# A change to a kernel

A Trainium2 kernel in raw Bass. Each change is traced through the code before it is run; then its result is given, and at the end why.

## The inputs

From the reference program:

~~~python
kernel_name = 'mk_vit_tower_d1_tok_img768_r4_592249'
~~~

The reference program's inputs, by name, type and shape:

~~~text
x: float32 [8, 3, 64, 64]
L0_tok_W0: float32 [64, 48]
L0_tok_b0: float32 [64]
L0_tok_W1: float32 [64, 192]
L0_tok_b1: float32 [64]
L0_tok_W2: float32 [64, 768]
L0_tok_b2: float32 [64]
L0_tok_Wf: float32 [192, 192]
L0_tok_bf: float32 [192]
L0_tok_idx0: int32 [4096]
L0_tok_idx1: int32 [1024]
L0_tok_idx2: int32 [256]
L0_attn_W_qkv: float32 [192, 576]
L0_attn_W_out: float32 [192, 192]
L0_attn_b_out: float32 [192]
L0_ffn_norm_scale: float32 [192]
L0_ffn_gate_w: float32 [16, 192]
L0_ffn_gate_b: float32 [16]
L0_ffn_mlp1_w: float32 [16, 768, 192]
L0_ffn_mlp1_b: float32 [16, 768]
L0_ffn_mlp2_w: float32 [16, 192, 384]
L0_ffn_mlp2_b: float32 [16, 192]
~~~

## The kernel

This version passes the check below. Parts that the changes do not touch are left out, as marked.

~~~python
import numpy as np
import concourse.bass as bass
from concourse import mybir
from contextlib import ExitStack
F32 = mybir.dt.float32
F16 = mybir.dt.float16
I32 = mybir.dt.int32
U32 = mybir.dt.uint32
ALU = mybir.AluOpType
ACT = mybir.ActivationFunctionType
AX = mybir.AxisListType
P = 128
NB, NTOK, D = 8, 256, 192
NT = NB * NTOK // P
ROWS = NB * NTOK
D1 = D - P
EMB, GP, CH = 64, 16, 3
HD = 16
NH, NH0 = D // HD, P // HD
HW = HD + 1
ND0 = NH0 * HW
NDW = NH * HW
QW = 2 * P
NE, TOPK, HID = 16, 4, 384
QT = ROWS // P
TILES = ROWS * TOPK // P + NE - 1
STEPS = TILES
RING = 8
ROWC = D1 + 3
CAP = ROWS + P
# ... lines 31 to 36 stand in the diff
SQ = 2.0 ** 9
LN_EPS, RMS_EPS, ATT_EPS = 1e-5, 1e-5, 1e-6
LIMIT, ALPHA = 7.0, 1.702
SIGMAX = float(1.0 / (1.0 + np.exp(-np.float64(LIMIT * ALPHA))))
MAGIC = 1597463007.0
K3 = float(np.sqrt(0.375))
def build(nc, x0, x1, x2, idx, w0t, w1t, w2t, wft, bcol, wqk, wo, gw, gb, m1a, m1c, m2, b2, sraw,
          c32, c16, p1, p2, pads, out):
    with ExitStack() as ctx:
        def sb(name, shape, dt=F32):
            return ctx.enter_context(nc.sbuf_tensor(name, shape, dt))
        def sem(name):
            return ctx.enter_context(nc.semaphore(name))
        xs = nc.dram_tensor("xs", [NE * CAP + P, ROWW], F32, kind="Internal").ap()
        acc_odd = nc.dram_tensor("acc_odd", [ROWS + P, D], F32, kind="Internal").ap()
        W1s = sb("W1s", [P, NE, 4, 2 * HID], F16)
        W2s = sb("W2s", [P, NE, 2, HC * D], F16)
        C32 = sb("C32", [P, 128 + ND0 + 16 + 2 + NE])
        C16 = sb("C16", [P, 128 * 3 + ND0 + 2 * NE], F16)
# ... lines 56 to 61 left out
        ident16, ustrict, ones16 = C16[:, 0:128], C16[:, 128:256], C16[:, 256:384]
        den16 = C16[:, 384:384 + ND0]
        base16 = C16[:, 384 + ND0:384 + ND0 + 2 * NE]
        idx_sb = sb("idx_sb", [P, 42 + NT], I32)
# ... lines 66 to 71 left out
        WQK16 = sb("WQK16", [P, 4, QW + 2 * D], F16)
        GW = sb("GW", [P, 2, NE])
        GS = sb("GS", [P, 2, NE])
        GS16 = sb("GS16", [P, 4, NE], F16)
# ... lines 76 to 78 left out
        h_all = sb("h_all", [P, NT, D])
# ... lines 80 to 82 left out
        def carve(shape, dt=F32, parts=P):
            n = 1
            for k in shape:
                n *= k
            words = n if dt != F16 else n // 2
            a = mark[0]
            mark[0] += words
            assert mark[0] <= RW, mark[0]
            v = R[0:parts, a:a + words]
            if dt != F32:
                v = v.bitcast(dt)
            if len(shape) == 1:
                return v
            names = "abcde"[:len(shape)]
            return v.rearrange("p (" + " ".join(names) + ") -> p " + " ".join(names),
                               **{names[k]: shape[k] for k in range(len(shape))})
# ... lines 99 to 135 left out
        bst, mv, mv2 = carve([NT, 6]), carve([NT, 2]), carve([NT, 2])
        rs1, ve1 = carve([NT]), carve([NT])
        nw, nmr = carve([NT]), carve([NT])
        vv, rr = carve([2, 2, 2]), carve([2, 2, 2])
        nw2 = carve([2, 3, 4])
        hn, hr = carve([2, D]), carve([2, 2, 2 * D], F16)
        tail = mark[0]
        hnT = carve([2, 3, 256], F16)
        ek, rk, phk = carve([2, D]), carve([2, D]), carve([2, 2, D])
        vx = carve([2, 2, NDW])
        eq, rq, phq = carve([2 * 256]), carve([2 * 256]), carve([2, 256])
        kvm = carve([NDW])
        assert mark[0] <= RW - 2 * ROWS
        rowb = carve([BUFS, 2, ROWW])
        rows = rowb.rearrange("p s t n -> p (s t n)").bitcast(F16).rearrange("p (s t n) -> p s t n", s=BUFS, t=2)
        att, zz = carve([2, D]), carve([2, 2 * NH])
        attT = carve([2, 256])
        tp = carve([2, D])
        g_all = carve([NT, NE])
        ys, combT = carve([2, D]), carve([2 * P], parts=NE)
# ... lines 156 to 164 stand in the diff
        mark[0] = 4 * D
        Ct, Cb = carve([2, 3, P], F16), carve([2, P], F16, parts=67)
        sg, lin, uu, av = (carve([2, HID]) for _ in range(4))
        ah, al = carve([2, HID], F16), carve([2, HID], F16)
        yv = carve([4, D])
        tab = sb("tab", [1, 2, P], I32)
        prow = sb("prow", [1, NE], I32)
        Grw = carve([RING * ROWW])
        Gr = Grw.bitcast(F16).rearrange("p (s n) -> p s n", s=RING)
        Gr32 = Grw.rearrange("p (s n) -> p s n", s=RING)
        pairs = [ctx.enter_context(nc.psum_tensor(f"pair{k}", [P, 2, 512], F32)) for k in range(4)]
        bank = [pairs[(k + 1) // 2 % 4][:, (k + 1) % 2, :] for k in range(8)]
        kvb = pairs[1]
        hntb = bank[0][:, 0:384].bitcast(F16)
        tptb = bank[7][:, 0:384].bitcast(F16)
        l1pair = [pairs[3], pairs[2]]
        l0bank = [bank[2], bank[7]]
        trs = [bank[0][:, 0:256].bitcast(F16), bank[7][:, 0:256].bitcast(F16)]
        s_c = sem("s_consts_loaded"); s_idx = sem("s_idx_loaded"); s_lw = sem("s_level_weights_loaded")
        s_aw = sem("s_attention_weights_loaded")
        s_raw = [sem(f"s_expert_loaded{e}") for e in range(NE)]
        s_dup = sem("s_high_tails_doubled")
        s_sr = sem("s_scales_ready"); s_hi = sem("s_high_parts"); s_lo = sem("s_low_parts");
        s_g2 = sem("s_level2_gathered"); s_g1 = sem("s_level1_gathered"); s_g0 = [sem(f"s_level0_gathered{k}") for k in range(2)]
        s_by = sem("s_by_batch"); s_x = sem("s_level_matmul"); s_xe = sem("s_level_copied_by_vector"); s_xa = sem("s_level_copied_by_scalar")
        s_ms = sem("s_constants_set")
        s_h = sem("s_h_matmul"); s_he = sem("s_h_copied")
        s_dv = sem("s_vector_chain")
        s_fs = sem("s_first_statistics"); s_hn = sem("s_hn"); s_hh = sem("s_hn_high"); s_hr = sem("s_hn_rows"); s_hnt = sem("s_hn_transposed"); s_hnte = sem("s_hnT_copied")
        s_kv = sem("s_kv"); s_q = sem("s_q"); s_ke = sem("s_k_parts"); s_qe = sem("s_q_parts")
        s_phk = sem("s_phi_k"); s_phq = sem("s_phi_q")
        s_stt = sem("s_state"); s_kvm = sem("s_state_masked"); s_nd = sem("s_num_den"); s_atr = sem("s_att_rows"); s_att_t = sem("s_att_transposed")
        s_att = sem("s_attT_copied"); s_o = sem("s_attention_out"); s_h2 = sem("s_h2")
        s_tp = sem("s_tp"); s_th = sem("s_high_rows"); s_tpt = sem("s_tp_transposed"); s_tpte = sem("s_tpT_copied")
        s_ga = sem("s_gate"); s_row = sem("s_rows_ready")
        s_z = sem("s_zero_rows"); s_zd = sem("s_zeros_stored"); s_cT = sem("s_comb_transposed"); s_cc = sem("s_combT_copied")
        s_b2 = sem("s_second_bias"); s_ys = sem("s_second_bias_copied"); s_yd = [sem(f"s_second_bias_stored{k}") for k in range(2)]
# ... lines 202 to 209 stand in the diff
        s_gr = [sem(f"s_tile_loaded{k}") for k in range(RING)]
        s_tr = sem("s_tile_transposed"); s_tc = sem("s_tile_copied"); s_l1 = sem("s_hidden"); s_sg = sem("s_sigmoid")
        s_lin = sem("s_linear_clipped"); s_u = sem("s_gated"); s_a = sem("s_a"); s_at = sem("s_a_transposed"); s_ahi = sem("s_a_high"); s_alo = sem("s_a_low")
        s_l2 = sem("s_y"); s_y = sem("s_y_weighted"); s_sc = [sem(f"s_scattered{k}") for k in range(2)]
        s_fin = sem("s_final")
        block = ctx.enter_context(nc.Block())
# ... lines 216 to 221 stand in the diff
            for e in experts:
                a = eng.value_load(prow[0:1, e:e + 1], min_val=0, max_val=NE * CAP - P)
                eng.dma_start(xs[bass.ds(a, P), :], pads).then_inc(s_pad, 16)
        @block.sync
        def _(sp):
            sp.dma_start(idx_sb[:, :], idx).then_inc(s_idx, 16)
            sp.dma_start(C32[:, :], c32).then_inc(s_c, 16)
            sp.dma_start(C16[:, :], c16).then_inc(s_c, 16)
            sp.dma_start(srow_raw[:, :], sraw).then_inc(s_c, 16)
            def load_expert(e):
                a, c, d = raw(e)
                sp.dma_start(a, m1a[e, :, :]).then_inc(s_raw[e], 16)
                sp.dma_start(c[0:D1, :], m1c[e, 0:D1, :]).then_inc(s_raw[e], 16)
                sp.dma_start(c[D1:ROWC, :], m1c[e, D1:ROWC, :]).then_inc(s_raw[e], 16)
                sp.dma_start(d, m2[e, :, :]).then_inc(s_raw[e], 16)
            for e in range(NE - 3):
                load_expert(e)
            sp.dma_start(WQK, wqk.rearrange("(k p) n -> p k n", p=P)).then_inc(s_aw, 16)
            sp.dma_start(GW[:, :, :], gw.rearrange("(k p) n -> p k n", p=P)).then_inc(s_aw, 16)
            sp.dma_start(GB[:, :], gb).then_inc(s_aw, 16)
            sp.dma_start(WO[:, 0, :], wo[0:P, :]).then_inc(s_aw, 16)
            sp.dma_start(WO[0:D1 + 1, 1, :], wo[P:D + 1, :]).then_inc(s_aw, 16)
            load_expert(NE - 3)
            load_expert(NE - 2)
            sp.wait_ge(s_by, 2)
            sp.wait_ge(s_x, 6)
            load_expert(NE - 1)
            sp.wait_ge(s_lo, NE)
            sp.dma_start(W1s[D1:P, :, 2, :], W1s[0:D1, :, 2, :]).then_inc(s_dup, 16)
            sp.wait_ge(s_z, 1)
            sp.dma_start(acc_odd[ROWS:ROWS + P, :], lz[:, :]).then_inc(s_zd, 16)
            sp.dma_start(out[ROWS:ROWS + P, :], lz[:, :]).then_inc(s_zd, 16)
            sp.dma_start(xs[NE * CAP:NE * CAP + P, :], pads).then_inc(s_pad, 16)
            ov = out[0:ROWS, :].rearrange("(t p) n -> p t n", p=P)
            av_odd = acc_odd[0:ROWS, :].rearrange("(t p) n -> p t n", p=P)
            def store_bias(b):
                sp.wait_ge(s_ys, b + 1)
                sp.dma_start(av_odd[:, 2 * b:2 * b + 2, :], ys).then_inc(s_yd[b % 2], 16)
            for b in range(NB):
                sp.wait_ge(s_base, b + 1)
                sp.dma_start(ov[:, 2 * b:2 * b + 2, :], h_all[:, 2 * b:2 * b + 2, :]).then_inc(s_based, 16)
                if b >= 2:
                    store_bias(b - 2)
            store_pads(sp, range(0, NE // 2))
            store_bias(NB - 2)
# ... lines 267 to 274 stand in the diff
                    sp.wait_ge(s_sc[t % 2], 16 * ((t - RING) // 2 + 1))
                sp.dma_start(Gr32[:, t % RING, :], xs[bass.ds(off, P), :]).then_inc(s_gr[t % RING], 16)
        @block.gpsimd
        def _(po):
            po.memset(lz[:, :], 0.0).then_inc(s_z, 1)
            po.wait_ge(s_z, 1)
            po.memset(CT1[D1:D1 + 1, :], 1.0).then_inc(s_ms, 1)
            po.wait_ge(s_ms, 1)
            po.wait_ge(s_idx, 16)
            def take(dst, src, col, s):
                po.indirect_dma_start(out=dst, out_offset=None, in_=src,
                                      in_offset=bass.IndirectOffsetOnAxis(ap=idx_sb[:, col:col + 1], axis=0)).then_inc(s, 16)
            for j in range(2):
                take(G2w[:, 384 * j:384 * (j + 1)], x2, 40 + j, s_g2)
            for j in range(8):
                take(G1w[:, 96 * j:96 * (j + 1)], x1, 32 + j, s_g1)
            for k in range(2):
                for j in range(16):
                    q = 16 * k + j
                    take(G0w[:, 24 * q:24 * (q + 1)], x0, q, s_g0[k])
            po.wait_ge(s_h, 1)
            po.wait_ge(s_lo, NE)
            po.memset(vx[:, :, :, :], 1.0).then_inc(s_ms, 1)
            po.wait_ge(s_ms, 2)
# ... lines 299 to 327 stand in the diff
                po.wait_ge(s_yd[k], 16 * NB // 2)
            po.wait_ge(s_based, 16 * NB)
            for t in range(STEPS):
                po.wait_ge(s_y, t + 1)
                wait(po, s_sc[t % 2], 16 * (t // 2))
                li = Gr32[:, t % RING, D + NE:D + NE + 1].bitcast(I32)
                po.indirect_dma_start(out=(out, acc_odd)[t % 2], out_offset=bass.IndirectOffsetOnAxis(ap=li, axis=0),
                                      in_=yv[:, t % 4, :], in_offset=None, compute_op=ALU.add).then_inc(s_sc[t % 2], 16)
            for k in range(2):
                po.wait_ge(s_sc[k], 16 * ((STEPS + 1 - k) // 2))
            po.dma_start(out[0:ROWS, :], acc_odd[0:ROWS, :], accum_op=ALU.add, max_dma_last_dim=4096).then_inc(s_fin, 16)
            po.wait_ge(s_fin, 16)
        chain = {}
        def link(eng, ins):
            chain["n"] = chain.get("n", 0) + 1
            ins.then_inc(s_dv, 1)
            eng.wait_ge(s_dv, chain["n"])
        @block.vector
        def _(ve):
            ve.wait_ge(s_c, NCONST)
            ve.tensor_scalar(srow[:, :], srow_raw[:, 0:3], S1, None, ALU.mult).then_inc(s_sr, 1)
            ve.wait_ge(s_sr, 1)
            def low(e):
                a, c, d = raw(e)
                ve.wait_ge(s_hi, e + 1)
                ve.scalar_tensor_tensor(out=W1s[:, e, 1, :], in0=a, scalar=srow[:, 0:1],
                                        in1=W1s[:, e, 0, :], op0=ALU.mult, op1=ALU.subtract)
                ve.scalar_tensor_tensor(out=W1s[0:ROWC, e, 3, :], in0=c, scalar=srow[0:ROWC, 1:2],
                                        in1=W1s[0:ROWC, e, 2, :], op0=ALU.mult, op1=ALU.subtract)
                ve.scalar_tensor_tensor(out=W2s[:, e, 1, :], in0=d, scalar=S2,
                                        in1=W2s[:, e, 0, :], op0=ALU.mult, op1=ALU.subtract).then_inc(s_lo, 1)
# ... lines 359 to 369 left out
            def copy_level0(k):
                ve.wait_ge(s_x, 17 + 4 * k)
                ve.tensor_scalar(CT0v[0:EMB, 0:4, k, :], l0bank[0][0:EMB, :].rearrange("p (b t) -> p b t", b=4),
                                 BC[0:EMB, 0:1], None, ALU.add).then_inc(s_xe, 1)
# ... lines 374 to 399 left out
            ve.tensor_scalar(GS[:, 0, :], GW[:, 0, :], srow_raw[:, 0:1], None, ALU.mult)
            ve.tensor_scalar(GS[:, 1, :], GW[:, 1, :], srow_raw[:, 3:4], None, ALU.mult).then_inc(s_gs, 1)
            ve.wait_ge(s_ah, 1)
            ve.scalar_tensor_tensor(out=WQK16[:, 1, :], in0=WQK[:, 0, :], scalar=SQ, in1=WQK16[:, 0, :],
                                    op0=ALU.mult, op1=ALU.subtract)
            ve.scalar_tensor_tensor(out=WQK16[0:D1, 3, :], in0=WQK[0:D1, 1, :], scalar=SQ, in1=WQK16[0:D1, 2, :],
                                    op0=ALU.mult, op1=ALU.subtract)
            ve.scalar_tensor_tensor(out=GS16[:, 1, :], in0=GS[:, 0, :], scalar=SQ, in1=GS16[:, 0, :],
                                    op0=ALU.mult, op1=ALU.subtract)
            ve.scalar_tensor_tensor(out=GS16[0:D1, 3, :], in0=GS[0:D1, 1, :], scalar=SQ, in1=GS16[0:D1, 2, :],
                                    op0=ALU.mult, op1=ALU.subtract).then_inc(s_al, 1)
# ... lines 411 to 417 left out
            def rsqrt(y, v, s0):
                link(ve, ve.tensor_scalar(y.bitcast(I32), v.bitcast(I32), -0.5, MAGIC, ALU.mult, ALU.add))
                link(ve, ve.scalar_tensor_tensor(out=s0, in0=y, scalar=K3, in1=v, op0=ALU.mult, op1=ALU.mult))
                link(ve, ve.tensor_tensor(s0, s0, y, ALU.mult))
                link(ve, ve.scalar_tensor_tensor(out=s0, in0=s0, scalar=-1.25 / K3, in1=s0, op0=ALU.add, op1=ALU.mult))
                link(ve, ve.scalar_tensor_tensor(out=y, in0=s0, scalar=1.875, in1=y, op0=ALU.add, op1=ALU.mult))
                link(ve, ve.scalar_tensor_tensor(out=s0, in0=y, scalar=-0.5, in1=v, op0=ALU.mult, op1=ALU.mult))
                link(ve, ve.tensor_tensor(s0, s0, y, ALU.mult))
                link(ve, ve.scalar_tensor_tensor(out=y, in0=s0, scalar=1.5, in1=y, op0=ALU.add, op1=ALU.mult))
            def first_statistics(b0, b1):
# ... lines 428 to 431 left out
                link(ve, ins)
                for t in range(t0, t1):
                    ins = ve.bn_aggr(mv[:, t, :], bst[:, t, :])
                link(ve, ins)
                link(ve, ve.tensor_scalar(ve1[:, t0:t1], mv[:, t0:t1, 1], LN_EPS, None, ALU.add))
                rsqrt(rs1[:, t0:t1], ve1[:, t0:t1], nw[:, t0:t1])
                ve.scalar_tensor_tensor(out=nmr[:, t0:t1], in0=mv[:, t0:t1, 0], scalar=-1.0, in1=rs1[:, t0:t1],
                                        op0=ALU.mult, op1=ALU.mult).then_inc(s_fs, 1)
            def normalise(b):
                p = b % 2
                wait(ve, s_hr, b)
                for j in range(2):
                    t = 2 * b + j
                    ins = ve.tensor_scalar(hn[:, j, :], h_all[:, t, :], mv[:, t, 0:1], rs1[:, t:t + 1],
                                           ALU.subtract, ALU.mult)
# ... lines 447 to 452 left out
            def phi_k(b):
                p = b % 2
                ve.wait_ge(s_ke, b + 1)
                wait(ve, s_stt, b - 1)
                ve.scalar_tensor_tensor(out=phk[:, p, :, :], in0=ek, scalar=1.0, in1=rk,
                                        op0=ALU.min, op1=ALU.add).then_inc(s_phk, 1)
            def phi_q(b):
                p = b % 2
                ve.wait_ge(s_qe, b + 1)
                wait(ve, s_nd, b)
                ve.scalar_tensor_tensor(out=phq.rearrange("p k n -> p (k n)"), in0=eq, scalar=1.0, in1=rq,
                                        op0=ALU.min, op1=ALU.add).then_inc(s_phq, 1)
            def mask_state(b):
                p = b % 2
                ve.wait_ge(s_stt, b + 1)
                wait(ve, s_nd, b)
                ve.tensor_tensor(kvm[:, 0:ND0], bank[4][:, 0:ND0], bmask, ALU.mult)
                ve.tensor_tensor(kvm[0:D1, ND0:NDW], bank[4][0:D1, ND0:NDW], bmask[0:D1, 0:NDW - ND0],
                                 ALU.mult).then_inc(s_kvm, 1)
            def divide(b):
# ... lines 473 to 476 left out
                link(ve, ve.tensor_scalar(z, nd[:, :, HD], ATT_EPS, None, ALU.add))
                link(ve, ve.reciprocal(z, z))
                wait(ve, s_att_t, b)
                ve.tensor_tensor(att.rearrange("p t (h d) -> p (t h) d", d=HD), nd[:, :, 0:HD],
                                 z.rearrange("p (g d) -> p g d", d=1).broadcast_to([P, 2 * NH, HD]),
                                 ALU.mult).then_inc(s_atr, 1)
            def second_statistics(b):
                h2 = h_all[:, 2 * b:2 * b + 2, :]
                ve.wait_ge(s_o, b + 1)
                link(ve, ve.tensor_tensor(h2, h2, bank[6][:, 0:2 * D].rearrange("p (t n) -> p t n", t=2), ALU.add))
# ... lines 487 to 492 left out
                ins.then_inc(s_mv, 1)
            def roots(b):
                p = b % 2
                var = mv2[:, 2 * b:2 * b + 2, 1]
                f = "p a t -> p (a t)"
                y, v = rr[:, p, :, :].rearrange(f), vv[:, p, :, :].rearrange(f)
                s0, s1, s2 = nw2[:, p, 0, :], nw2[:, p, 1, :], nw2[:, p, 2, :]
                ve.wait_ge(s_mv, b + 1)
                wait(ve, s_base, b - 1)
                link(ve, ve.tensor_scalar(vv[:, p, 0, :], var, LN_EPS, None, ALU.add))
                link(ve, ve.scalar_tensor_tensor(out=vv[:, p, 1, :], in0=vv[:, p, 0, :], scalar=RMS_EPS, in1=var,
                                                 op0=ALU.mult, op1=ALU.add))
                rsqrt(y, v, s0)
                ve.scalar_tensor_tensor(out=s1.rearrange("p (a t) -> p a t", a=2),
                                        in0=mv2[:, 2 * b:2 * b + 2, 0:1].rearrange("p t a -> p a t").broadcast_to([P, 2, 2]),
                                        scalar=-1.0, in1=rr[:, p, :, :], op0=ALU.mult, op1=ALU.mult)
                ve.tensor_scalar(s2[:, 0:2], rr[:, p, 0, :], 1.0, None, ALU.add).then_inc(s_rr, 1)
# ... lines 510 to 515 stand in the diff
                ve.wait_ge(s_ga, b + 1)
                ve.scalar_tensor_tensor(out=g_all[:, 2 * b:2 * b + 2, :],
                                        in0=bank[7][:, 384:416].rearrange("p (t e) -> p t e", t=2), scalar=1.0 / SQ,
                                        in1=GB[:, :].rearrange("p (t e) -> p t e", t=1).broadcast_to([P, 2, NE]),
                                        op0=ALU.mult, op1=ALU.add).then_inc(s_gc, 1)
            full = [P, 2, TOPK, NE]
            def choose(b):
                p = b % 2
                ve.wait_ge(s_gc, b + 1)
                for j in range(2):
                    ins = ve.max(mx8[:, j, :], g_all[:, 2 * b + j, :])
# ... lines 527 to 533 stand in the diff
                                          ix8[:, :, 0:TOPK].rearrange("p t (k e) -> p t k e", e=1).broadcast_to(full), ALU.is_equal))
                with nc.allow_low_precision(reason="sums of zeros and one one are exact"):
                    ve.tensor_reduce(Mx[:, 2 * b:2 * b + 2, :], oh[:, p].rearrange("p t k e -> p t e k"), AX.X,
                                     ALU.add).then_inc(s_mr, 1)
                ve.wait_ge(s_mr, b + 1)
# ... lines 539 to 553 stand in the diff
                ve.wait_ge(s_rp, b + 1)
                ranks = bank[5][:, 416:416 + 2 * NE].rearrange("p (t k e) -> p t k e", t=2, k=1).broadcast_to(full)
                ve.tensor_tensor(ohw[:, :, :, :], oh[:, p], ranks, ALU.mult).then_inc(s_ru, 1)
                ve.wait_ge(s_ru, b + 1)
                with nc.allow_low_precision(reason="whole numbers below 65536"):
                    ve.tensor_reduce(sl_i[:, b % BUFS, :].rearrange("p (t k) -> p t k", t=2), ohw[:, :, :, :], AX.X,
                                     ALU.add).then_inc(s_sl, 1)
                ve.wait_ge(s_sl, b + 1)
            first_statistics(0, 2)
            normalise(0)
            low_normal(0)
            normalise(1)
            low_normal(1)
            first_statistics(2, 4)
            phi_k(0)
            phi_q(0)
            for s in range(NB):
# ... lines 571 to 600 left out
            ve.wait_ge(s_cn, 1)
            ve.tensor_tensor(prow[:, :], bank[3][0:1, 0:NE], capb[0:1, :], ALU.add).then_inc(s_pr, 1)
            weights(NB - 1)
            slots(NB - 1)
            link(ve, ve.tensor_scalar(cnt[:, 0, :], bank[3][:, 0:NE], 127.0, None, ALU.add))
            link(ve, ve.tensor_copy(cnt_i, cnt[:, 0, :]))
            link(ve, ve.tensor_single_scalar(cnt_i, cnt_i, 7, ALU.logical_shift_right))
            link(ve, ve.tensor_copy(cnt[:, 1, :], cnt_i))
            link(ve, ve.tensor_tensor_scan(cnt[:, 2, :], ones16[:, 0:NE], cnt[:, 1, :], 0.0, ALU.mult, ALU.add))
            ve.tensor_scalar(cnt[:, 4, :], cnt[:, 2, :], pcol, None, ALU.is_le)
            link(ve, ve.tensor_tensor(cnt[:, 3, :], cnt[:, 2, :], cnt[:, 1, :], ALU.subtract))
            ve.tensor_reduce(tt_e[:, 0:1], cnt[:, 4, :], AX.X, ALU.add)
            link(ve, ve.scalar_tensor_tensor(out=cnt[:, 5, :], in0=cnt[:, 3, :], scalar=float(-P), in1=capb,
                                             op0=ALU.mult, op1=ALU.add))
            ve.tensor_scalar(cnt[:, 0, :], iota16, tt_e[:, 0:1], None, ALU.is_equal)
            ve.tensor_scalar(tt_e[:, 1:2], tt_e[:, 0:1], float(NE - 1), None, ALU.min)
            link(ve, ve.tensor_scalar(tt_e[:, 4:5], tt_e[:, 0:1], float(NE), None, ALU.is_lt))
            link(ve, ve.tensor_tensor(cnt[:, 0, :], cnt[:, 0, :], cnt[:, 5, :], ALU.mult))
            link(ve, ve.tensor_reduce(tt_e[:, 3:4], cnt[:, 0, :], AX.X, ALU.add))
            link(ve, ve.tensor_scalar(tt_e[:, 3:4], tt_e[:, 3:4], offcol, None, ALU.add))
            ve.tensor_scalar(tt_e[:, 2:3], tt_e[:, 3:4], tt_e[:, 4:5], float(NE * CAP), ALU.mult, ALU.add).then_inc(s_tabt, 1)
            ve.wait_ge(s_tabp, 1)
            ve.tensor_copy(tab.rearrange("p a t -> p (a t)"), bank[2][0:1, 0:2 * P]).then_inc(s_tab, 1)
            def gated(t):
# ... lines 625 to 630 left out
                ve.scalar_tensor_tensor(out=uu[:, p, :], in0=bank[1 + 2 * p][:, 0:HID], scalar=LIMIT * S1,
                                        in1=lin[:, p, :], op0=ALU.min, op1=ALU.mult).then_inc(s_u, 1)
            def times_sigmoid(t):
                p = t % 2
                ve.wait_ge(s_u, t + 1)
                ve.scalar_tensor_tensor(out=av[:, p, :], in0=sg[:, p, :], scalar=SIGMAX, in1=uu[:, p, :],
                                        op0=ALU.min, op1=ALU.mult).then_inc(s_a, 1)
            def low_half(t):
                p = t % 2
                ve.wait_ge(s_ahi, t + 1)
                ve.scalar_tensor_tensor(out=al[:, p, :], in0=bank[6][:, 0:HID], scalar=SA / (S1 * S1),
                                        in1=ah[:, p, :], op0=ALU.mult, op1=ALU.subtract).then_inc(s_alo, 1)
            for t in range(-2, STEPS - 1):
                if t + 2 < STEPS:
# ... lines 645 to 647 left out
                if t + 2 < STEPS:
                    times_sigmoid(t + 2)
        @block.scalar
        def _(ac):
# ... lines 652 to 656 left out
            def high(e):
                a, c, d = raw(e)
                ac.wait_ge(s_raw[e], 64)
                wait(ac, s_lo, e - 1)
                ac.activation(W1s[:, e, 0, :], a, ACT.Copy, scale=srow[:, 0:1])
                ac.activation(W1s[0:ROWC, e, 2, :], c, ACT.Copy, scale=srow[0:ROWC, 2:3])
                ac.activation(W2s[:, e, 0, :], d, ACT.Copy, scale=S2).then_inc(s_hi, 1)
# ... lines 664 to 718 left out
            def second_norm(b):
                p = b % 2
                ac.wait_ge(s_rr, b + 1)
                wait(ac, s_row, b)
# ... lines 723 to 726 left out
            def high_normal(b):
                p = b % 2
                ac.wait_ge(s_hn, b + 1)
                wait(ac, s_hnt, b - 1)
                ac.activation(hr[:, p, :, 0:D], hn, ACT.Copy).then_inc(s_hh, 1)
            def copy_hnT(b):
                p = b % 2
                ac.wait_ge(s_hnt, b + 1)
                wait(ac, s_q, b - 1)
                ac.activation(hnT[:, p, :, :].rearrange("p c n -> p (c n)"), hntb, ACT.Copy).then_inc(s_hnte, 1)
            def kv_parts(b):
                p = b % 2
                ac.wait_ge(s_kv, b + 1)
                wait(ac, s_phk, b)
                wait(ac, s_stt, b - 1)
                ac.activation(ek, kvb[:, :, 0:D], ACT.Exp, scale=1.0 / SQ)
                ac.activation(rk, kvb[:, :, 0:D], ACT.Relu, scale=1.0 / SQ)
                for j in range(2):
                    ins = ac.activation(vx[:, p, j, :].rearrange("p (h w) -> p h w", w=HW)[:, :, 0:HD],
                                        kvb[:, j, D:2 * D].rearrange("p (h d) -> p h d", d=HD), ACT.Copy, scale=1.0 / SQ)
                ins.then_inc(s_ke, 1)
            def q_parts(b):
                ac.wait_ge(s_q, b + 1)
                wait(ac, s_phq, b)
                ac.activation(eq, bank[3], ACT.Exp, scale=1.0 / SQ)
                ac.activation(rq, bank[3], ACT.Relu, scale=1.0 / SQ).then_inc(s_qe, 1)
            def copy_attT(b):
                ac.wait_ge(s_att_t, b + 1)
                wait(ac, s_o, b)
                ac.activation(attT[:, 0, :], bank[6][:, 0:256], ACT.Copy)
                ac.activation(attT[0:D1, 1, :], bank[6][0:D1, 256:512], ACT.Copy).then_inc(s_att, 1)
# ... lines 758 to 765 stand in the diff
                ac.wait_ge(s_tpt, b + 1)
                wait(ac, s_ga, b - 1)
                ac.activation(tpT[:, p, :, :].rearrange("p c n -> p (c n)"), tptb, ACT.Copy).then_inc(s_tpte, 1)
            def base(b):
                p = b % 2
                for j in range(2):
                    h = h_all[:, 2 * b + j, :]
                    ins = ac.activation(h, h, ACT.Identity, scale=nw2[:, p, 2, j:j + 1], bias=nw2[:, p, 1, j:j + 1])
                ins.then_inc(s_base, 1)
            def copy_combT(b):
                ac.wait_ge(s_cT, b + 1)
                wait(ac, s_b2, b)
                ac.activation(combT, bank[7][0:NE, 0:2 * P], ACT.Copy, scale=SA * S2).then_inc(s_cc, 1)
            def copy_bias(b):
                ac.wait_ge(s_b2, b + 1)
                if b:
                    ac.wait_ge(s_yd[(b - 1) % 2], 16 * ((b - 1) // 2 + 1))
                ac.activation(ys, bank[0][:, 0:2 * D].rearrange("p (t n) -> p t n", t=2), ACT.Copy).then_inc(s_ys, 1)
            def exp_top(b):
                ac.wait_ge(s_nx, b + 1)
                ac.activation(ew[:, b % 2, :, :], ew[:, b % 2, :, :], ACT.Exp).then_inc(s_ex, 1)
# ... lines 787 to 837 left out
            def copy_tile(t):
# ... lines 839 to 841 left out
                ac.activation(Cb[0:D1, p, :], trs[p][0:D1, 128:256], ACT.Copy).then_inc(s_tc, 1)
# ... lines 843 to 846 left out
            def high_half(t):
                p = t % 2
                ac.wait_ge(s_at, t + 1)
                ac.activation(ah[:, p, :], bank[6][:, 0:HID], ACT.Copy, scale=SA / (S1 * S1)).then_inc(s_ahi, 1)
            def weighted(t):
                e = ac.value_load(tab[0:1, 0, t:t + 1], min_val=0, max_val=NE - 1)
# ... lines 853 to 855 left out
                ac.activation(yv[:, t % 4, :], bank[5][:, 0:D], ACT.Copy,
                              scale=Gr32[:, t % RING, bass.ds(e + D, 1)]).then_inc(s_y, 1)
            for t in range(-3, STEPS):
                if t + 3 < STEPS:
                    copy_tile(t + 3)
                if 0 <= t + 2 < STEPS:
                    sigmoid(t + 2)
                if 0 <= t + 1 < STEPS:
# ... lines 864 to 867 left out
        def _(pe):
            mm = pe.matmul
            def keep_busy(o, n):
                for _ in range(n):
                    mm(o, ident16, W2s[:, 0, 0, 0:512], start=True, stop=True)
# ... lines 873 to 894 left out
            for k in range(4):
                wait(pe, s_xa, k - 1)
# ... lines 897 to 906 left out
            for k in range(2):
                if k == 1:
                    keep_busy(bank[6], 20)
# ... lines 910 to 922 left out
            def embed(b):
                wait(pe, s_he, b - 3)
# ... lines 925 to 932 left out
            def hn_transposes(b):
                p = b % 2
                pe.wait_ge(s_hr, b + 1)
                wait(pe, s_hnte, b)
                wait(pe, s_ys, b - 4)
# ... lines 938 to 942 left out
            def tp_transposes(b):
                p = b % 2
                pe.wait_ge(s_row, b + 1)
                wait(pe, s_gc, b)
                wait(pe, s_cc, b)
                for j in range(2):
                    for c in range(3):
                        ins = pe.transpose(tptb[:, 256 * c + P * j:256 * c + P * (j + 1)],
                                           rows[:, b % BUFS, j, P * c:P * (c + 1)], ident16)
                ins.then_inc(s_tpt, 1)
            def kv(b):
                p = b % 2
                pe.wait_ge(s_hnte, b + 1)
                wait(pe, s_ke, b)
# ... lines 957 to 965 left out
            def query(b):
                p = b % 2
                wait(pe, s_qe, b)
# ... lines 969 to 977 left out
            def state(b):
                p = b % 2
                pe.wait_ge(s_phk, b + 1)
                wait(pe, s_kvm, b)
                a, c = bank[4][:, 0:ND0], bank[4][0:D1, ND0:NDW]
                mm(a, ones16[0:1, :], den16[0:1, :], start=True, stop=False)
                for j in range(2):
                    mm(a, phk[:, p, j, 0:P], vx[:, p, j, 0:ND0], start=False, stop=j == 1)
                mm(c, ones16[0:1, 0:D1], den16[0:1, 0:NDW - ND0], start=True, stop=False)
# ... lines 987 to 989 left out
            def num_den(b):
# ... lines 991 to 993 left out
                wait(pe, s_atr, b)
                wait(pe, s_ru, b - 2)
# ... lines 996 to 1002 left out
            def att_transposes(b):
                p = b % 2
                pe.wait_ge(s_atr, b + 1)
                wait(pe, s_h2, b)
# ... lines 1007 to 1025 left out
                    mm(o, tpT[:, p, 0, t], GS16[:, 0, :], start=True, stop=False)
                    mm(o, tpT[:, p, 0, t], GS16[:, 1, :], start=False, stop=False)
                    mm(o, tpT[:, p, 2, t], GS16[:, 0, :], start=False, stop=False)
                    mm(o, tpT[:, p, 1, t], GS16[:, 2, :], start=False, stop=False)
                    ins = mm(o, tpT[0:D1, p, 1, t], GS16[0:D1, 3, :], start=False, stop=True)
                ins.then_inc(s_ga, 1)
            def comb_transposes(b):
                pe.wait_ge(s_cb, b + 1)
                pe.wait_ge(s_gc, b + 1)
                wait(pe, s_cc, b)
                for j in range(2):
                    ins = pe.transpose(bank[7][0:NE, P * j:P * (j + 1)], rowb[:, b % BUFS, j, D:D + NE], ident)
                ins.then_inc(s_cT, 1)
            def second_bias(b):
                pe.wait_ge(s_cc, b + 1)
                wait(pe, s_ys, b)
                for j in range(2):
                    ins = mm(bank[0][:, D * j:D * (j + 1)], combT[:, P * j:P * (j + 1)], B2[:, :], start=True, stop=True)
# ... lines 1044 to 1065 stand in the diff
            embed(6)
            embed(7)
            pe.wait_ge(s_aw, 16 * 5)
            pe.wait_ge(s_al, 1)
            kv(0)
            query(0)
            pe.wait_ge(s_he, NB)
            for s in range(NB):
                state(s)
                if s >= 1:
                    project(s - 1)
                if s + 1 < NB:
                    hn_transposes(s + 1)
                if s >= 2:
                    tp_transposes(s - 2)
                num_den(s)
                if s >= 2:
                    gate(s - 2)
                if s + 1 < NB:
                    kv(s + 1)
                    query(s + 1)
                att_transposes(s)
                if s >= 2:
                    ranks(s - 2)
                if s >= 2:
# ... lines 1091 to 1098 stand in the diff
            gate(NB - 2)
            second_bias(NB - 3)
            keep_busy(bank[1], 16)
            ranks(NB - 2)
            comb_transposes(NB - 2)
            tp_transposes(NB - 1)
            keep_busy(bank[1], 8)
            gate(NB - 1)
            keep_busy(bank[1], 12)
            counts()
            ranks(NB - 1)
            second_bias(NB - 2)
            comb_transposes(NB - 1)
            second_bias(NB - 1)
            keep_busy(bank[1], 8)
            pe.wait_ge(s_tabt, 1)
# ... lines 1115 to 1137 stand in the diff
                    mm(o, Ct[:, p, 0, :], W1s[:, e, 0, c], start=True, stop=False)
                    mm(o, Ct[:, p, 2, :], W1s[:, e, 0, c], start=False, stop=False)
                    mm(o, Ct[:, p, 0, :], W1s[:, e, 1, c], start=False, stop=False)
                    mm(o, Ct[:, p, 1, :], W1s[:, e, 2, c], start=False, stop=False)
                    ins = mm(o, Cb[0:67, p, :], W1s[0:67, e, 3, c], start=False, stop=True)
                ins.then_inc(s_l1, 1)
            def hidden_transposes(t):
                pe.wait_ge(s_a, t + 1)
                wait(pe, s_alo, t)
                for m in range(HC):
                    ins = pe.transpose(bank[6][:, P * m:P * (m + 1)], av[:, t % 2, P * m:P * (m + 1)], ident)
                ins.then_inc(s_at, 1)
# ... lines 1150 to 1157 stand in the diff
                        ins = mm(bank[5][:, 0:D], a[:, p, P * m:P * (m + 1)], W2s[:, e, w, D * m:D * (m + 1)],
                           start=k == 0, stop=k == 3 * HC - 1)
                        k += 1
                ins.then_inc(s_l2, 1)
            experts[0] = expert(0)
            for t in range(-3, STEPS):
                if t + 3 < STEPS:
                    tile_transposes(t + 3)
                if 0 <= t + 2 < STEPS:
                    hidden(t + 2)
                if 0 < t + 3 < STEPS:
                    experts[t + 3] = expert(t + 3)
                if 0 <= t + 1 < STEPS:
                    hidden_transposes(t + 1)
                if 0 <= t:
                    down(t)
def kernel(x, L0_tok_W0, L0_tok_b0, L0_tok_W1, L0_tok_b1, L0_tok_W2, L0_tok_b2, L0_tok_Wf, L0_tok_bf,
# ... lines 1175 to 1189 left out
    ids = _np.arange(ROWS, dtype=i0.dtype).reshape(NT, P).T
# ... lines 1191 to 1198 left out
    gb = _np.broadcast_to(A(L0_ffn_gate_b)[None], (P, NE))
# ... lines 1200 to 1229 left out
    def interpolation(n):
# ... lines 1231 to 1235 left out
        _np.add.at(m, (lo, _np.arange(NTOK)), 1 - w)
        _np.add.at(m, (hi, _np.arange(NTOK)), w)
# ... lines 1238 to 1257 left out
~~~

## The check

Each version is built for the chip and then run in the instruction-level simulator with its race detector on. The run must end, and the outputs must be finite and agree with the reference within bounds. A version can fail by a data race, a semaphore race, a deadlock, NaN or inf, wrong values, a read of memory that it has not written, or a refusal by the build. The simulator fills memory that was never written with NaN and refuses most reads of bytes that still belong to an earlier tile.

## Change 1, to the kernel above

~~~diff
--- before.py
+++ after.py
@@ -31,6 +31,7 @@
 HC = HID // P
 ROWW = D + NE + 1
 BUFS = 4
+WAYS = 2
 S1 = 2.0 ** 9
 S2 = 2.0 ** 9
 SA = 2.0 ** 9
@@ -156,9 +157,9 @@
         tpT = WA[:, 0:768].bitcast(F16).rearrange("p (s c n) -> p s c n", s=2, c=3)
         oh = WA[:, 1024:1280].rearrange("p (s t k e) -> p s t k e", s=2, t=2, k=TOPK)
         mx8, ix8 = carve([2, 8]), carve([2, 8], U32)
-        ew, es = carve([2, 2, TOPK]), carve([2])
+        ew, es, cw = carve([2, 2, NE]), carve([2]), carve([2, NE])
         ohw = carve([2, TOPK, NE])
-        Mx, Mall = carve([NT, NE], F16), carve([NB, NE], F16)
+        Mx = carve([NT, NE], F16)
         sl_i = carve([BUFS, 8], I32)
         mark[0] = tail
         cnt_i, cnt, tt_e = carve([NE], I32), carve([6, NE]), carve([6])
@@ -202,8 +203,8 @@
         s_mv = sem("s_second_statistics"); s_rr = sem("s_second_roots")
         s_gs = sem("s_gate_weights_scaled"); s_gc = sem("s_gates_copied"); s_ah = sem("s_attention_weights_high"); s_al = sem("s_attention_weights_low")
         s_nx = sem("s_top_negated"); s_ex = sem("s_top_exp"); s_cb = sem("s_comb_ready")
-        s_mr = sem("s_members"); s_ma = sem("s_members_summed"); s_rp = sem("s_rank"); s_ru = sem("s_rank_used"); s_sl = sem("s_slots")
-        s_idr = sem("s_row_numbers"); s_sct = [sem(f"s_rows_scattered{k}") for k in range(2)]
+        s_mr = sem("s_members"); s_rp = sem("s_rank"); s_ru = sem("s_rank_used"); s_sl = sem("s_slots")
+        s_sct = [sem(f"s_rows_scattered{k}") for k in range(WAYS)]
         s_cn = sem("s_counts"); s_pr = sem("s_pad_starts"); s_pad = sem("s_pads_stored")
         s_base = sem("s_base"); s_based = sem("s_base_stored")
         s_tabt = sem("s_table_columns"); s_tabp = sem("s_table_row"); s_tab = sem("s_table_ready")
@@ -216,6 +217,8 @@
         def wait(eng, s, v):
             if v > 0:
                 eng.wait_ge(s, v)
+        def scattered(n, k):
+            return (n + WAYS - 1 - k) // WAYS
         NCONST = 3 * 16
         def store_pads(eng, experts):
             eng.wait_ge(s_pr, 1)
@@ -267,8 +270,8 @@
             store_bias(NB - 1)
             sp.wait_ge(s_tab, 1)
             sp.wait_ge(s_pad, 16 * (NE + 1))
-            for k in range(2):
-                sp.wait_ge(s_sct[k], 16 * 4 * NB)
+            for k in range(WAYS):
+                sp.wait_ge(s_sct[k], 16 * scattered(8 * NB, k))
             for t in range(STEPS):
                 off = sp.value_load(tab[0:1, 1, t:t + 1], min_val=0, max_val=NE * CAP)
                 if t >= RING:
@@ -299,29 +302,19 @@
             po.wait_ge(s_h, NB)
             po.memset(attT[D1:D1 + 1, 1, :], 1.0).then_inc(s_ms, 1)
             po.wait_ge(s_ms, 3)
-            po.memset(Mall[:, 0, :], 0.0).then_inc(s_ma, 1)
-            po.wait_ge(s_ma, 1)
             for b in range(NB):
                 q = b % BUFS
-                if b < NB - 1:
-                    po.wait_ge(s_mr, b + 1)
-                    po.tensor_tensor(Mall[:, b + 1, :], Mall[:, b, :], Mx[:, 2 * b, :], ALU.add).then_inc(s_ma, 1)
-                    po.wait_ge(s_ma, 2 * b + 2)
-                    po.tensor_tensor(Mall[:, b + 1, :], Mall[:, b + 1, :], Mx[:, 2 * b + 1, :], ALU.add).then_inc(s_ma, 1)
-                    po.wait_ge(s_ma, 2 * b + 3)
                 po.wait_ge(s_sl, b + 1)
-                po.tensor_copy(rowb[:, q, :, D + NE:D + NE + 1].bitcast(I32),
-                               idx_sb[:, 42 + 2 * b:42 + 2 * b + 2].rearrange("p (t n) -> p t n", n=1)).then_inc(s_idr, 1)
-                po.wait_ge(s_idr, b + 1)
                 for j in range(2):
                     for k in range(TOPK):
                         n = TOPK * j + k
-                        wait(po, s_sct[n % 2], 16 * (4 * b + n // 2))
+                        i = 8 * b + n
+                        wait(po, s_sct[i % WAYS], 16 * scattered(i, i % WAYS))
                         po.indirect_dma_start(out=xs, out_offset=bass.IndirectOffsetOnAxis(ap=sl_i[:, q, n:n + 1], axis=0),
-                                              in_=rowb[:, q, j, :], in_offset=None).then_inc(s_sct[n % 2], 16)
+                                              in_=rowb[:, q, j, :], in_offset=None).then_inc(s_sct[i % WAYS], 16)
             po.wait_ge(s_tab, 1)
-            for k in range(2):
-                po.wait_ge(s_sct[k], 16 * 4 * NB)
+            for k in range(WAYS):
+                po.wait_ge(s_sct[k], 16 * scattered(8 * NB, k))
             po.memset(Cb[D1:67, :, :], 1.0).then_inc(s_ms, 1)
             po.wait_ge(s_zd, 16 * 2)
             for k in range(2):
@@ -510,6 +503,8 @@
             def low_rows(b):
                 ve.wait_ge(s_th, b + 1)
                 r2 = rows[:, b % BUFS, :, :]
+                ve.tensor_copy(rowb[:, b % BUFS, :, D + NE:D + NE + 1].bitcast(I32),
+                               idx_sb[:, 42 + 2 * b:42 + 2 * b + 2].rearrange("p (t n) -> p t n", n=1))
                 ve.tensor_tensor(r2[:, :, D:D + D1], tp[:, :, P:D], r2[:, :, P:D], ALU.subtract)
                 ve.tensor_tensor(r2[:, :, D + D1:2 * D], tp[:, :, 0:P], r2[:, :, 0:P], ALU.subtract).then_inc(s_row, 1)
             def gates(b):
@@ -527,7 +522,7 @@
                 link(ve, ins)
                 for j in range(2):
                     ins = ve.max_index(ix8[:, j, :], mx8[:, j, :], g_all[:, 2 * b + j, :])
-                ve.tensor_tensor(ew[:, p, :, :], mx8[:, :, 0:TOPK], mx8[:, :, 0:1].broadcast_to([P, 2, TOPK]),
+                ve.tensor_tensor(ew[:, p, :, :], g_all[:, 2 * b:2 * b + 2, :], mx8[:, :, 0:1].broadcast_to([P, 2, NE]),
                                  ALU.subtract).then_inc(s_nx, 1)
                 link(ve, ins)
                 link(ve, ve.tensor_tensor(oh[:, p], iota16.rearrange("p (a k e) -> p a k e", a=1, k=1).broadcast_to(full),
@@ -539,15 +534,12 @@
             def weights(b):
                 p = b % 2
                 ve.wait_ge(s_ex, b + 1)
-                link(ve, ve.tensor_reduce(es[:, :], ew[:, p, :, :], AX.X, ALU.add))
+                link(ve, ve.tensor_tensor(cw[:, :, :], ew[:, p, :, :], Mx[:, 2 * b:2 * b + 2, :], ALU.mult))
+                link(ve, ve.tensor_reduce(es[:, :], cw[:, :, :], AX.X, ALU.add))
                 link(ve, ve.reciprocal(es[:, :], es[:, :]))
-                link(ve, ve.scalar_tensor_tensor(out=ew[:, p, :, :], in0=ew[:, p, :, :], scalar=1.0 / (SA * S2),
-                                                 in1=es[:, :].rearrange("p (t k) -> p t k", k=1).broadcast_to([P, 2, TOPK]),
-                                                 op0=ALU.mult, op1=ALU.mult))
-                link(ve, ve.tensor_tensor(ohw[:, :, :, :], oh[:, p],
-                                          ew[:, p, :, :].rearrange("p t (k e) -> p t k e", e=1).broadcast_to(full), ALU.mult))
-                ve.tensor_reduce(rowb[:, b % BUFS, :, D:D + NE], ohw[:, :, :, :].rearrange("p t k e -> p t e k"), AX.X,
-                                 ALU.add).then_inc(s_cb, 1)
+                ve.scalar_tensor_tensor(out=rowb[:, b % BUFS, :, D:D + NE], in0=cw[:, :, :], scalar=1.0 / (SA * S2),
+                                        in1=es[:, :].rearrange("p (t k) -> p t k", k=1).broadcast_to([P, 2, NE]),
+                                        op0=ALU.mult, op1=ALU.mult).then_inc(s_cb, 1)
                 ve.wait_ge(s_cb, b + 1)
             def slots(b):
                 p = b % 2
@@ -758,8 +750,9 @@
             def high_rows(b):
                 p = b % 2
                 ac.wait_ge(s_tp, b + 1)
-                for k in range(2):
-                    wait(ac, s_sct[k], 16 * 4 * (b - BUFS + 1))
+                for k in range(WAYS):
+                    if b >= BUFS:
+                        ac.wait_ge(s_sct[k], 16 * scattered(8 * (b - BUFS + 1), k))
                 ac.activation(rows[:, b % BUFS, :, 0:D], tp, ACT.Copy).then_inc(s_th, 1)
             def copy_tpT(b):
                 p = b % 2
@@ -1044,22 +1037,20 @@
                 ins.then_inc(s_b2, 1)
             def ranks(b):
                 pe.wait_ge(s_mr, b + 1)
-                pe.wait_ge(s_ma, 2 * b + 1)
                 wait(pe, s_ru, b)
                 o = bank[5][:, 416:416 + 2 * NE]
                 mm(o, ones16[0:1, :], base16[0:1, :], start=True, stop=False)
+                for t in range(2 * b):
+                    mm(o, ones16, Mx[:, t:t + 1, :].broadcast_to([P, 2, NE]), start=False, stop=False)
                 mm(o, ustrict, Mx[:, 2 * b:2 * b + 2, :].rearrange("p t e -> p (t e)"), start=False, stop=False)
-                for j in range(2):
-                    mm(o[:, NE * j:NE * (j + 1)], ones16, Mall[:, b, :], start=False, stop=False)
                 mm(o[:, NE:2 * NE], ones16, Mx[:, 2 * b, :], start=False, stop=True).then_inc(s_rp, 1)
             def counts():
                 pe.wait_ge(s_mr, NB)
-                pe.wait_ge(s_ma, 2 * NB - 1)
                 pe.wait_ge(s_qe, NB)
                 o = bank[3][:, 0:NE]
-                mm(o, ones16, Mall[:, NB - 1, :], start=True, stop=False)
-                mm(o, ones16, Mx[:, NT - 2, :], start=False, stop=False)
-                mm(o, ones16, Mx[:, NT - 1, :], start=False, stop=True).then_inc(s_cn, 1)
+                for t in range(NT):
+                    ins = mm(o, ones16, Mx[:, t, :], start=t == 0, stop=t == NT - 1)
+                ins.then_inc(s_cn, 1)
             for b in range(6):
                 embed(b)
             hn_transposes(0)
@@ -1091,8 +1082,8 @@
                     comb_transposes(s - 2)
                 if s >= 3:
                     second_bias(s - 3)
-                elif s + 1 < NB:
-                    keep_busy(bank[0], 8 if s == 0 else 5)
+                if s + 1 < NB:
+                    keep_busy(bank[0] if s < 3 else bank[2], 8 if s == 0 else 5 if s < 3 else 3)
             pe.wait_ge(s_ke, NB)
             project(NB - 1)
             tp_transposes(NB - 2)
@@ -1115,23 +1106,23 @@
             for k in range(2):
                 ins = mm(bank[2][0:1, P * k:P * (k + 1)], tt_e[:, 1 + k:2 + k], ident, start=True, stop=True)
             ins.then_inc(s_tabp, 1)
-            keep_busy(bank[1], 40)
+            n = 8 * NB - 7
+            pe.wait_ge(s_sct[n % WAYS], 16 * (n // WAYS + 1))
+            keep_busy(bank[1], 28)
             pe.wait_ge(s_dup, 16)
             pe.wait_ge(s_tab, 1)
             def tile_transposes(t):
                 pe.wait_ge(s_gr[t % RING], 16 * (t // RING + 1))
-                wait(pe, s_tc, t - 1)
                 for c in range(3):
                     ins = pe.transpose(trs[t % 2][:, P * c:P * (c + 1)], Gr[:, t % RING, P * c:P * (c + 1)], ident16)
                 ins.then_inc(s_tr, 1)
             def expert(t):
-                return bass.ds(pe.value_load(tab[0:1, 0, t:t + 1], min_val=0, max_val=NE - 1), 1)
+                return bass.ds(pe.value_load(tab[0:1, 0, t:t + 1]), 1)
             experts = {}
             def hidden(t):
                 p = t % 2
                 e = experts[t]
                 pe.wait_ge(s_tc, t + 1)
-                wait(pe, s_u, t - 1)
                 for m in range(2):
                     o = bank[1 + m + 2 * p][:, 0:HID]
                     c = slice(HID * m, HID * (m + 1))
@@ -1150,8 +1141,9 @@
             def down(t):
                 p = t % 2
                 e = experts.pop(t)
-                pe.wait_ge(s_alo, t + 1)
                 wait(pe, s_y, t)
+                if t == STEPS - 1:
+                    pe.wait_ge(s_alo, t + 1)
                 k = 0
                 for m in range(HC):
                     for a, w in ((ah, 0), (al, 0), (ah, 1)):
~~~

### Trace

1. Hunks in order.
- `WAYS = 2`; `scattered(n, k)` added; `s_sct` sized by `WAYS`.
- Carves: `ew` becomes [2,2,NE], `cw` [2,NE] is new, `Mall` goes; `s_ma` and `s_idr` go.
- sp, po and `high_rows`: `s_sct` waits rewritten through `scattered`.
- po: `Mall` sums and the row-number copy removed; the copy moves to vector `low_rows` (`rowb` word D+NE).
- `choose`, `weights`: exp over all 16 gates, masked by `Mx`, written to `rowb[..., D:D+NE]`.
- `ranks` (bank[5]) and `counts` (bank[3]) sum `Mx` by matmul.
- `keep_busy` goes to bank[2] for s = 3..6.
- PE waits on `s_sct` before the tile loop.
- `tile_transposes` loses `s_tc`, `hidden` loses `s_u`, `down` keeps `s_alo` only for the last t; `expert` loses its bounds.

2. `scattered` counts. `scattered(64, 0)` = 65//2 = 32 and `scattered(64, 1)` = 32, so both waits are 512 = 16·4·8. For po, i = 0, 1 give 0; i = 2 gives 1; i = 3 gives 1; i = 63 gives 31 = 4·7 + 3. `high_rows(4)` gives 4, so 64, as before. All values are unchanged.

3. New PE wait. n = 57, so `pe.wait_ge(s_sct[1], 464)`, the 29th scatter on that semaphore. Could the 30th (i = 59) fill the count? po issues i = 59 only after `wait(po, s_sct[1], 16*29)`, so one DMA is in flight per semaphore and 464 is unambiguous. Scatter 57 needs `s_sl >= 8`, from `ranks(7)`, issued earlier on PE. No cycle forms.

4. Row numbers. `low_rows(b)` writes word 208 after `s_th >= b+1`, and `high_rows(b)` waited for the scatters of b−4, so slot reuse is ordered. Its neighbours touch f16 columns 0:384, words 0:192, which are disjoint. The reader chain is `s_row` → `tp_transposes` → `gate` → `choose` → `ranks` → `slots` → `s_sl` → po. `idx_sb` reaches vector through po's `s_idx` wait, the gathers and the embedding matmuls. This read is ordered.

5. `weights`. `Mx` is written in `choose`, which ends with `ve.wait_ge(s_mr, b + 1)`; `ew` arrives by `s_ex`. `cw` and `es` are linked, and the closing `wait_ge(s_cb)` guards reuse. Exponents are at most 0, and the top gate gives 1, so `es >= 1`. exp·mask/sum is the same top-4 softmax. Growth is 48 + 32 − 64 = 16 words.

6. `ranks` and `counts`. For b = 0 the loop is empty. For b = 7 it adds tiles 0..13 to both halves, which is the old `Mall[:, 7]`. `s_mr >= b+1` covers all earlier `Mx`. One `start=True` opens each group. `counts` sums 16 tiles, at most 2048 in fp32. The moving operand `broadcast_to([P, 2, NE])` has a zero step; the Trainium skill does not say whether TensorE accepts that. It stays a small build risk, as does the unbounded `value_load`.

7. Bank map: `bank[k] = pairs[(k+1)//2 % 4][:, (k+1) % 2]`. bank[0] = pair0[1], bank[1] = pair1[0], bank[2] = pair1[1], bank[3] = pair2[0], bank[7] = pair0[0]. Since `kvb = pairs[1]`, kvb is bank[1] and bank[2].

8. `keep_busy(bank[2], 3)` at s = 3. It writes all 512 columns of pair1[1] with `start=True`. Earlier in that trip `kv(4)` was issued, and ACT reads its result in `kv_parts(4)`:
`ac.activation(ek, kvb[:, :, 0:D], ...)`, the same for `rk`, then `kvb[:, j, D:2*D]` for j = 0, 1, with `s_ke` reaching 5.
Those reads cover bank[2]. PE's own wait on `s_ke` is `wait(pe, s_ke, b)` in `kv(b)`: `s_ke >= 4` at `kv(4)`, and 5 only at `kv(5)` in the next trip. Does another wait imply `kv_parts(4)` is done before `keep_busy`?
- `query(4)`: `s_qe >= 4`, which is `q_parts(3)`.
- `att_transposes(3)`: `s_atr >= 4` from `divide(3)`, which follows `num_den(3)`, issued before `kv(4)`; `s_h2 >= 3` is older.
- `ranks(1)`: `s_mr >= 2`. `comb_transposes(1)`: `s_cb >= 2`, which needs ACT `exp_top(1)` through `s_ex`.
- `second_bias(0)`: `s_cc >= 1`, an older ACT copy.

The open link is `s_cb`. If ACT issues `kv_parts(s+1)` before `exp_top(s-2)`, or vector issues `phi_k(s+1)` (waits `s_ke >= s+2`) before `choose` or `weights(s-2)`, the order follows. Both loops are left out (571–600, 787–837). The printed PE order fits such a chain: `kv(s+1)` precedes `ranks(s-2)` and `comb_transposes(s-2)`, and `exp_top(s-2)` can only follow `gate(s-2)` and `choose(s-2)`. It does not prove it. No printed line orders the write after the read. The epilogue's `pe.wait_ge(s_ke, NB)` precedes the `keep_busy(bank[1], ...)` calls and guards them directly; the new call has no such guard.

9. `tile_transposes(t)` without `s_tc >= t-1`. It overwrites `trs[t%2]`, last read by `copy_tile(t-2)`. It is issued in trip t−3; trip t−4 issued `hidden(t-2)`, which waits `s_tc >= t-1`. For t = 2: trip −2 holds `hidden(0)` with `s_tc >= 1`. For t = 78, `hidden(76)` waits 77. The wait is implied.

10. `hidden(t)` without `s_u >= t-1`. It overwrites the banks read by `gated(t-2)`. Trip t−3 issued `hidden_transposes(t-2)`, which waits `s_a >= t-1`, and `times_sigmoid(t-2)` waited `s_u >= t-1`. For t = 2: trip −1 waits `s_a >= 1`. `times_sigmoid` reads `sg`, so the sigmoid's read of the bank precedes it, through a wait in left-out lines. Closed for `s_u` by `pe.wait_ge(s_a, t + 1)`.

11. `down(t)` without `s_alo`. In the same trip `hidden_transposes(t+1)` runs `wait(pe, s_alo, t+1)` when t+1 < 79. For t = 0 that is `s_alo >= 1`. For t = 78 the call is absent and the kept wait gives 79. `ah` is covered because `low_half` waits `s_ahi`.

12. Removed po block. It carried the `s_mr` and `s_ma` waits; po still waits `s_sl`, which follows `weights(b)` in the printed epilogue order, so `rowb[..., D:D+NE]` is complete before the scatters.

13. Weighing. Counts, values and the three removed waits close. The bank[2] write lands on live k/v data and has no printed guard against ACT's `kv_parts(s+1)` reads. Only an indirect chain through unprinted loop order could close it. The Trainium skill, "PSUM — Partial Sum Buffer", states that two engines on one bank and quadrant at once collide. The race would be met at s = 3, ahead of any wrong values. The forecast is a data race on bank[2], held with moderate confidence; a pass is the main alternative, and a build refusal is a distant third.

Verdict before the run: it fails with a data race (chance of passing: 42 in 100).

### Result

The version failed with a data race.

~~~text
PsumBankConflict: PSUM bank conflict (core 0): PE WRITE(pair1) and the earlier Activation READ(pair1) both use PSUM bank 3, partitions 0-31, and nothing orders them: the earlier instruction is Activation instruction #152 and engine PE is only synchronized with Activation instructions through #148.
Prior Instruction I-4169 : ACT Activation out=[dt.float32@R_set+3924:[[11136, 128], [17, 12], [1, 16]]] in=[dt.float32@pair1_set+704:[[1024, 128], [1, 192]], 0, 0.001953125, 0] func=ActivationFunctionType.Copy  update:S[s_k_parts]++1
Current Instruction I-6935 :  PE Matmult out=[dt.float32@pair1_set+512:[[1024, 128], [1, 512]]] in=[dt.float16@W2s_set:[[18432, 128], [1, 512]], dt.float16@C16_set:[[552, 128], [1, 128]]] start_tensor_calc=True stop_tensor_calc=True tile_size=(128, 128) tile_position=(0, 0) 
~~~

## Trying a fix

Step 8 found this fault. The PE write at `pair1_set+512`, 512 columns, is `keep_busy(bank[2], 3)`; the Activation #152 read at word 704 = 512 + 192 is `kv_parts` copying `kvb[:, 1, D:2*D]`. PE is ordered only through #148. The call needs `s_ke >= s + 2` in front of it.

~~~diff
--- before.py
+++ after.py
@@ -1084,4 +1084,6 @@
                     second_bias(s - 3)
                 if s + 1 < NB:
+                    if s >= 3:
+                        pe.wait_ge(s_ke, s + 2)
                     keep_busy(bank[0] if s < 3 else bank[2], 8 if s == 0 else 5 if s < 3 else 3)
             pe.wait_ge(s_ke, NB)
~~~

`kv_parts(s + 1)` raises `s_ke` to `s + 2` after its last read, so all its bank reads precede the write. No deadlock is added: right after `keep_busy`, `state(s + 1)` waits `s_phk >= s + 2`, which already needs that same `s_ke` count, with no PE signal between. The next increment needs `kv(s + 2)`, issued after the wait. What remains is a later fault hidden by this one, in the tile loop's removed waits or left-out lines. Chance of passing: 83 in 100.

The patched version passed the check.

The run confirms that `pe.wait_ge(s_ke, s + 2)` orders the filler after the last read of `kvb`. It cures the fault and keeps the change whole, `bank[2]` included. It gives up the overlap of that filler with `kv_parts(s + 1)`. The run as a whole shows no second fault in the tile loop, though it tested no removed wait alone, and the patched version was not run on a chip.

## Why change 1 failed

The Trainium skill, "PSUM — Partial Sum Buffer", gives the rule: two engines on one bank and quadrant at once raise a collision error, and colliding readers mostly get wrong data. Before the change the filler in this loop went only to `bank[0]`, for s < 3. On a chip nothing orders the two accesses, so they can collide; a filler write that lands first also overwrites k/v before it is read.

The trace in hindsight. Step 8 decided it, with the bank map of step 7. Step 8 left open a chain through left-out loops; the message settles that no such chain reaches the read. Step 10 (the sigmoid's wait) and step 12 (the in-loop order of `weights` and `slots`) also rested on left-out lines. The patched version keeps the zero-step `Mx` operand, the unbounded `value_load` and the three removed waits, so the builder and simulator accept them together.

To carry over. When a warm-up matmul is pointed at another PSUM bank, resolve every alias of that bank (here `kvb = pairs[1]`) and check that PE is ordered, by its own wait or through a chain of waits, after the last ScalarE or VectorE access of the current batch there, not only of the previous one.
